# A change to a kernel

A Trainium2 kernel in raw Bass. Each change is traced through the code before it is run; then its result is given, and at the end why.

## The inputs

The reference program's inputs, by name, type and shape:

~~~text
L0_attn_a_X_embed: float32 [8, 512, 256]
L0_attn_a_Wq: float32 [256, 256]
L0_attn_a_bq: float32 [256]
L0_attn_a_Wk: float32 [256, 256]
L0_attn_a_bk: float32 [256]
L0_attn_a_Wv: float32 [256, 256]
L0_attn_a_bv: float32 [256]
L0_attn_a_Wo: float32 [256, 256]
L0_attn_a_bo: float32 [256]
L0_attn_b_W_qkv: float32 [256, 768]
L0_attn_b_b_qkv: float32 [768]
L0_attn_b_W_out: float32 [256, 256]
L0_attn_b_b_out: float32 [256]
L0_attn_b_rel_bias: float32 [513, 16]
L0_ffn_Wg: float32 [256, 8]
L0_ffn_Ws1: float32 [256, 512]
L0_ffn_Ws3: float32 [256, 512]
L0_ffn_Ws2: float32 [512, 256]
L0_ffn_We1: float32 [8, 256, 512]
L0_ffn_We3: float32 [8, 256, 512]
L0_ffn_We2: float32 [8, 512, 256]
~~~

## The kernel

This version passes the check below. Parts that the changes do not touch are left out, as marked.

~~~python
import concourse.bass as bass
from concourse import mybir
from contextlib import ExitStack
F32 = mybir.dt.float32
F32R = mybir.dt.float32r
ALU = mybir.AluOpType
ACT = mybir.ActivationFunctionType
AX = mybir.AxisListType
P = 128
D = 256
KD = D // P
HEADS = 16
DH = D // HEADS
T = 4096
TILES = T // P
EPS = 1e-5
def wait(eng, sem, value):
    if not isinstance(value, int) or value > 0:
        eng.wait_ge(sem, value)
def wait_apart(eng, sem, value):
    wait(eng, sem, value)
    if not isinstance(value, int):
        eng.nop(nofuse=True)
def build_attention_a(nc, x_in, Wq, bq, Wk, bk, Wv, bv, Wo, bo, x_out, v_d, rs_d, slot_rows, ext_sb, ext_d):
    HT = 4
    R = P // HT
    L = R * HEADS
    G = 4
    EXT_COPIES = P // TILES
    SCALE = 1.0 / D
    with ExitStack() as ctx:
        def sb(name, shape, dt=F32):
            return ctx.enter_context(nc.sbuf_tensor("aa_" + name, shape, dt))
        def pb(name):
            return ctx.enter_context(nc.psum_tensor("aa_" + name, [P, 512], F32))
# ... lines 36 to 39 left out
        ident = sb("ident", [P, P])
        ident_r = sb("ident_r", [P, P], F32R)
        w_qkv = sb("w_qkv", [P, KD, 3 * D])
        w_o = sb("w_o", [P, KD, D])
        b_qkv = sb("b_qkv", [P, 3 * D])
# ... lines 45 to 50 left out
        xn = sb("xn", [P, 2, D])
        xn_T = sb("xn_T", [P, 2, KD, P])
        qk = sb("qk", [P, 2, 2 * D])
        v_t = sb("v_t", [P, 2, D])
        parts = sb("parts", [P, 2, HEADS, 8, DH])
        qk_T = sb("qk_T", [P, 2, HT, HEADS, R], F32R)
        k_T = sb("k_T", [P, 2, HT, HEADS * R], F32R)
        neg_max = sb("neg_max", [P, 8])
        e_t = sb("e_t", [P, G, HT, L])
        den = sb("den", [P, G, HT])
        inv = sb("inv", [P, G, HT])
        rs_sb = sb("rs_sb", [P, L])
        rs_t = sb("rs_t", [P, 2, HEADS])
        v_p = sb("v_p", [P, 2, D])
        x_p = sb("x_p", [P, 2, D])
        xb = sb("xb", [P, 2, D])
# ... lines 67 to 74 stand in the diff
        blank_zeroed = sem("blank_zeroed")
        blank_ready = sem("blank_ready")
        blanks_filled = sem("blanks_filled")
        ext_stored = sem("ext_stored")
        w_loaded = sem("w_loaded")
        wq_scaled = sem("wq_scaled")
        ident_zeroed = sem("ident_zeroed")
        ident_ready = sem("ident_ready")
# ... lines 83 to 88 left out
        xn_T_ready = sem("xn_T_ready")
        qk_ps = sem("qk_ps")
        v_ps = sem("v_ps")
        qk_ready = sem("qk_ready")
        v_ready = sem("v_ready")
# ... lines 94 to 97 left out
        t_by_act = sem("t_by_act")
        t_by_dve = sem("t_by_dve")
# ... lines 100 to 103 left out
        exp_done = sem("exp_done")
# ... lines 105 to 114 left out
        y_ready = sem("y_ready")
        y_stored = [sem(f"y_stored{p}") for p in range(2)]
        block = ctx.enter_context(nc.Block())
        def run(eng, step):
            step(0, 0, 0)
            step(1, 1, 0)
            with eng.Fori(1, TILES // 2) as h:
                step(2 * h, 0, h)
                step(2 * h + 1, 1, h)
        def has(i, back):
            return not isinstance(i, int) or i >= back
        PE_R = {1: -2, 5: -1, 9: 0, 13: 1}
        PE_OT, PE_WO, PE_XT, PE_QK, PE_V = 0, 3, 5, (11, 13), 14
        PE_T = {6: 0, 7: 1, 9: 2, 10: 3}
        ACT_OT, ACT_RS, ACT_XT = 0, 3, 4
        ACT_T = {5: 0, 8: 2}
        DVE_INV = {3: -1, 7: 0, 11: 1, 15: 2}
        DVE_Y, DVE_STATS, DVE_QK, DVE_V = 4, 9, 13, 15
        DVE_T = {8: 1, 11: 3}
        @block.sync
        def _(sp):
            def load_x(j, p, h):
                tile = j % TILES if isinstance(j, int) else sp.snap(j % TILES, min_val=0, max_val=TILES - 1)
                wait(sp, xn_ready, j - 1)
                sp.dma_start(x_t[:, p, :], x_in[bass.ts(tile, P), :]).then_inc(x_loaded[p], 16)
            def store_v(j, p, h):
                wait(sp, v_ready, j + 1)
                sp.dma_start(v_d[bass.ts(j, P), :], v_t[:, p, :]).then_inc(v_stored[p], 16)
            def move_k(j, p, h):
                wait(sp, t_by_act, 2 * j + 2)
                wait(sp, t_by_dve, 2 * j + 2)
                wait(sp, s_done, 16 * (j - 1))
                sp.dma_start(k_T[0:64, p, :, :].bitcast(F32),
# ... lines 148 to 161 left out
            def store_y(j, p, h):
                wait(sp, y_ready, j + 1)
                sp.dma_start(x_out[bass.ts(j, P), :], y_t[:, p, :]).then_inc(y_stored[p], 16)
            for w, part in ((Wq, 0), (Wk, 1), (Wv, 2)):
                sp.dma_start(w_qkv[:, :, part * D:(part + 1) * D], w.rearrange("(k p) n -> p k n", p=P))\
                    .then_inc(w_loaded, 16)
            for b, part in ((bq, 0), (bk, 1), (bv, 2)):
                sp.dma_start(b_qkv[:, part * D:(part + 1) * D], b.partition_broadcast(P)).then_inc(w_loaded, 16)
            sp.dma_start(w_o[:], Wo.rearrange("(k p) n -> p k n", p=P)).then_inc(w_loaded, 16)
# ... lines 171 to 207 left out
        def _(pool):
# ... lines 209 to 212 left out
            nc.gpsimd.memset(ident[:], 0.0).then_inc(ident_zeroed, 1)
            pool.wait_ge(ident_zeroed, 1)
            nc.gpsimd.affine_select(out=ident[:], in_=ident[:], compare_op=ALU.not_equal, fill=1.0, base=0,
                                    pattern=[[-1, P]], channel_multiplier=1).then_inc(ident_ready, 1)
            pool.wait_ge(ident_ready, 1)
            nc.gpsimd.tensor_copy(ident_r[:], ident[:]).then_inc(ident_ready, 1)
            nc.gpsimd.memset(minus_half[:], -0.5).then_inc(ident_zeroed, 1)
            pool.wait_ge(ident_zeroed, 2)
            def normalise(j, p, h):
                wait_apart(pool, mv_done, j + 1)
                nc.gpsimd.tensor_scalar(rstd[:, p:p + 1], mean_var[:, p, 1:2], EPS, None, ALU.add)\
# ... lines 224 to 229 left out
                nc.gpsimd.tensor_scalar(xn[:, p, :], x_t[:, p, :], mean_var[:, p, 0:1], rstd[:, p:p + 1],
                                        ALU.subtract, ALU.mult).then_inc(xn_ready, 1)
            def split(j, p, h):
                wait(pool, qk_ready, j + 1)
                wait_apart(pool, t_ps, 4 * (j - 1))
                for m, hi, lo in ((0, slice(0, 2), slice(2, 4)), (1, slice(4, 8, 2), slice(5, 8, 2))):
                    src = qk[:, p, m * D:(m + 1) * D].rearrange("p (c x) -> p c x", x=DH).unsqueeze(1)\
# ... lines 237 to 240 left out
                for m, hi, lo in ((0, slice(0, 2), slice(2, 4)), (1, slice(4, 8, 2), slice(5, 8, 2))):
                    src = qk[:, p, m * D:(m + 1) * D].rearrange("p (c x) -> p c x", x=DH).unsqueeze(1)\
# ... lines 243 to 246 left out
            def weigh(j, p, h):
                wait(pool, post_loaded[p], 48 * (h + 1))
                wait(pool, y_ready, j - 1)
                nc.gpsimd.tensor_tensor(xb[:, p, :], x_p[:, p, :], b_o[:], ALU.add).then_inc(xb_ready, 1)
                wait(pool, ot_ps, j - 1)
                nc.gpsimd.tensor_tensor(o_t[:, p, :].rearrange("p (c x) -> p c x", x=DH),
# ... lines 253 to 259 left out
            normalise(2, 0, 1)
            split(1, 1, 0)
            def step(i, p, h):
                if has(i, 1):
                    weigh(i - 1, 1 - p, h - 1 + p)
                normalise(i + 3, 1 - p, h + 1 + p)
                split(i + 2, p, h + 1)
            run(pool, step)
# ... lines 268 to 281 stand in the diff
                wait(act, s_done, 16 * (j - 1))
                wait(act, k_T_moved[p], 16 * ((j - p) // 2) if isinstance(j, int) else k_moves(j, p))
                nc.scalar.activation(t_out(p, n), M[T_BANK[n]][:].rearrange("p (c e r) -> p c e r", c=4, e=HT), ACT.Copy)\
                    .then_inc(t_by_act, 1)
            def exp(i, p, g, e):
                n = 16 * i + 4 * g + e
                wait(act, max_done, n + 1)
# ... lines 289 to 295 stand in the diff
                wait(act, rs_stored, 16 * j)
                nc.scalar.activation(rs_sb[:].rearrange("p (r c) -> p r c", c=HEADS),
                                     RS[:].rearrange("p (c r) -> p r c", c=HEADS), ACT.Copy).then_inc(rs_copied, 1)
# ... lines 299 to 305 stand in the diff
            copy_xn_T(0, 0, 0)
            copy_xn_T(1, 1, 0)
            copy_t(0, 0, 0)
            copy_t(0, 0, 2)
            def step(i, p, h):
                for s in range(16):
                    exp(i, p, s // 4, s % 4)
                    if s == ACT_OT and has(i, 2):
                        copy_o_T(i - 2)
                    if s == ACT_RS and has(i, 1):
                        copy_rs(i - 1)
                    if s == ACT_XT:
                        copy_xn_T(i + 2, p, h + 1)
                    if s in ACT_T:
                        copy_t(i + 1, 1 - p, ACT_T[s])
# ... lines 321 to 325 left out
        def _(dve):
            def statistics(j, p):
                wait(dve, x_loaded[p], 16 * (j // 2 + 1) if isinstance(j, int) else 8 * (j - p) + 16)
                wait(dve, mv_done, j)
                nc.vector.bn_stats(stats[:], x_t[:, p, :]).then_inc(stats_done, 1)
                wait(dve, stats_done, j + 1)
                wait_apart(dve, xn_ready, j - 1)
                nc.vector.bn_aggr(mean_var[:, p, :], stats[:]).then_inc(mv_done, 1)
# ... lines 334 to 344 stand in the diff
                wait(dve, s_done, 16 * (j - 1))
                wait(dve, k_T_moved[p], 16 * (j // 2) if isinstance(j, int) else 8 * (j - p))
                nc.vector.tensor_copy(t_out(p, n), M[T_BANK[n]][:].rearrange("p (c e r) -> p c e r", c=4, e=HT))\
# ... lines 348 to 354 stand in the diff
                nc.vector.reciprocal(inv[:, gp, :], den[:, gp, :]).then_inc(inv_done, 1)
            def add_residual(j, p):
# ... lines 357 to 363 stand in the diff
            nc.vector.tensor_scalar(w_qkv[:, :, 0:D], w_qkv[:, :, 0:D], -SCALE, None, ALU.mult).then_inc(wq_scaled, 1)
            nc.vector.tensor_scalar(b_qkv[:, 0:D], b_qkv[:, 0:D], -SCALE, None, ALU.mult).then_inc(wq_scaled, 1)
            dve.wait_ge(wq_scaled, 2)
            statistics(0, 0)
            statistics(1, 1)
            add_qk(0, 0)
            add_v(0, 0)
            statistics(2, 0)
# ... lines 372 to 375 left out
            def step(i, p, h):
                for s in range(16):
# ... lines 378 to 380 left out
                    if s == DVE_Y and has(i, 2):
# ... lines 382 to 384 left out
                    if s == DVE_STATS:
                        statistics(i + 3, 1 - p)
                    if s == DVE_QK:
                        add_qk(i + 2, p)
                    if s == DVE_V:
                        add_v(i + 2, p)
            run(dve, step)
            invert(4 * TILES - 1, 3)
            add_residual(TILES - 2, 0)
            add_residual(TILES - 1, 1)
        @block.tensor
# ... lines 396 to 433 stand in the diff
                                               .bitcast(F32R), ident_r[:])
# ... lines 435 to 442 stand in the diff
                if g == 0:
                    wait(pe, rs_copied, i)
                for e in range(4):
                    last = nc.tensor.matmul(RS[e * R:(e + 1) * R, :], inv[:, g, e:e + 1].broadcast_to([P, R]),
                                            e_t[:, g, e, :], start=g == 0, stop=g == 3)
                last.then_inc(rs_done, 1)
            def transpose_o(j, p):
# ... lines 450 to 463 stand in the diff
            pe.wait_ge(wq_scaled, 2)
            pe.wait_ge(k_T_padded, 1)
            transpose_x(0, 0)
            transpose_x(1, 1)
            for j in range(2):
                for k in range(KD):
                    project_qk(j, j, k)
# ... lines 471 to 473 left out
            def step(i, p, h):
                for s in range(16):
# ... lines 476 to 481 left out
                    if s == PE_OT and has(i, 2):
                        transpose_o(i - 2, p)
                    if s == PE_WO and has(i, 2):
                        output(i - 2, p)
                    if s == PE_XT:
                        transpose_x(i + 2, p)
                    if s in PE_T:
                        transpose_parts(i + 1, 1 - p, PE_T[s])
                    if s in PE_QK:
                        project_qk(i + 2, p, PE_QK.index(s))
                    if s == PE_V:
# ... lines 493 to 503 left out
SEQ = 512
IB = SEQ // P
EXT = SEQ + P - 1 + SEQ - P
TOEP = 2 * SEQ - P
def build_bias_rows(nc, rel_bias, ext_sb):
    NR = 2 * MAX_REL + 1
    LO = EXT // 2 - MAX_REL
    with ExitStack() as ctx:
        def sb(name, shape):
            return ctx.enter_context(nc.sbuf_tensor("rb_" + name, shape, F32))
        def sem(name):
            return ctx.enter_context(nc.semaphore("rb_" + name))
# ... lines 516 to 559 left out
def build_attention_b(nc, x_in, W_qkv, b_qkv_d, W_out, b_out, x_out, ext_d):
    N = TILES
    with ExitStack() as ctx:
        def sb(name, shape, dt=F32):
            return ctx.enter_context(nc.sbuf_tensor("ab_" + name, shape, dt))
        def pb(name):
            return ctx.enter_context(nc.psum_tensor("ab_" + name, [P, 512], F32))
# ... lines 567 to 570 left out
        VW = 32
        ident_r = sb("ident_r", [P, P], F32R)
        ident = ident_r[:].bitcast(F32)
        w_qkv = sb("w_qkv", [P, KD, 3 * D])
        w_o = sb("w_o", [P, KD, D])
        b_qkv = sb("b_qkv", [P, 3 * D])
# ... lines 577 to 583 left out
        xn = sb("xn", [P, 2, D])
        xn_T = sb("xn_T", [P, 2, KD, P])
        qk = sb("qk", [P, 2 * D])
# ... lines 587 to 589 left out
        k_T = sb("k_T", [P, 2, HEADS // 2, SEQ], F32R)
        v_t = sb("v_t", [P, 2, IB, HEADS, VW])
        neg_max = sb("neg_max", [P, 8])
        e_t = sb("e_t", [P, 8, SEQ])
# ... lines 594 to 596 left out
        o_t = sb("o_t", [P, 2, D])
        o_T = sb("o_T", [P, KD, P])
        x_p = sb("x_p", [P, 2, D])
        y_t = sb("y_t", [P, 2, D])
        S = [pb(f"s{i}") for i in range(3)]
        ET = [pb(f"et{i}") for i in range(2)]
        O = pb("o")
        M = [pb(f"m{i}") for i in range(2)]
# ... lines 605 to 618 left out
        xn_T_ready = sem("xn_T_ready")
        qk_ps = sem("qk_ps")
        v_ps = sem("v_ps")
        qk_ready = sem("qk_ready")
        v_ready = sem("v_ready")
# ... lines 624 to 626 left out
        t_by_act = sem("t_by_act")
        t_by_dve = sem("t_by_dve")
# ... lines 629 to 632 left out
        exp_done = sem("exp_done")
# ... lines 634 to 645 left out
        y_ready = sem("y_ready")
# ... lines 647 to 656 left out
        def has(i, back):
            return not isinstance(i, int) or i >= back
        LAG = 5
        PE_QK, PE_OUT, PE_XT, PE_WO, PE_OT, PE_V = 1, 3, 5, 6, 8, 10
        PE_T = {10: 0, 12: 1, 13: 2, 15: 3}
        PE_PV, ACT_O = 11, 12
        ACT_OUT, ACT_XT = 2, 3
        ACT_T = {9: 0, 12: 2, 14: 3}
        DVE_STATS, DVE_QK, DVE_Y, DVE_O, DVE_V, DVE_T1 = 1, 3, 7, 8, 10, 13
        def group_of(s, first):
            return (s - first) // 4 if (s - first) % 4 == 0 else None
        def in_prologue(j):
            return isinstance(j, int) and j < AHEAD
        def qk_of(j):
            return e_T[:, 0, 0, :, :].rearrange("p c t -> p (c t)") if in_prologue(j) and j % 2 else qk[:]
        def parts_of(j):
            lent = e_t[:, 0:4, :].rearrange("p (m a) (b x) -> p m (a b x)", m=2, x=DH)\
# ... lines 674 to 687 left out
        def _(sp):
            def load_x(j, k):
                tile = j % N if isinstance(j, int) else sp.snap(j % N, min_val=0, max_val=N - 1)
                wait(sp, xn_ready, j - 1)
                sp.dma_start(x_t[:, k % 2, :], x_in[bass.ts(tile, P), :]).then_inc(x_loaded[k % 2], 16)
            def move_q(j, k):
                wait_apart(sp, t_by_act, 3 * j + 1)
                wait_apart(sp, t_by_dve, j + 1)
# ... lines 696 to 700 left out
            def load_xp(i, k):
                wait(sp, y_ready, i - 1)
                sp.dma_start(x_p[:, k % 2, :], x_in[bass.ts(i, P), :]).then_inc(xp_loaded[k % 2], 16)
            def store_y(j, k):
                wait(sp, y_ready, j + 1)
                sp.dma_start(x_out[bass.ts(j, P), :], y_t[:, k % 2, :]).then_inc(y_stored[k % 2], 16)
            sp.dma_start(w_qkv[:], W_qkv.rearrange("(k p) n -> p k n", p=P)).then_inc(w_loaded, 16)
            sp.dma_start(b_qkv[:], b_qkv_d.partition_broadcast(P)).then_inc(w_loaded, 16)
            sp.dma_start(w_o[:], W_out.rearrange("(k p) n -> p k n", p=P)).then_inc(w_loaded, 16)
# ... lines 710 to 719 left out
            def step(i, k):
                if not isinstance(i, int) or i + 1 < N:
# ... lines 722 to 735 left out
        def _(pool):
            unity = o_t[:, 0, 0:P]
            nc.gpsimd.memset(unity, 0.0).then_inc(ident_zeroed, 1)
            nc.gpsimd.memset(minus_half[:], -0.5).then_inc(ident_zeroed, 1)
            nc.gpsimd.memset(v_t[:], 0.0).then_inc(v_cleared, 1)
# ... lines 741 to 746 left out
            nc.gpsimd.memset(v_t[:].rearrange("p b i h w -> p (b i h) w")[:, :, DH:DH + 1], 1.0).then_inc(v_ones, 1)
            def normalise(j, k):
                p = k % 2
                wait_apart(pool, mv_done, j + 1)
                nc.gpsimd.tensor_scalar(rstd[:, p:p + 1], mean_var[:, p, 1:2], EPS, None, ALU.add)\
# ... lines 752 to 757 left out
                nc.gpsimd.tensor_scalar(xn[:, p, :], x_t[:, p, :], mean_var[:, p, 0:1], rstd[:, p:p + 1],
                                        ALU.subtract, ALU.mult).then_inc(xn_ready, 1)
            def split(j):
                wait(pool, qk_ready, j + 1)
# ... lines 762 to 770 left out
            def add_bias(i, k):
                wait(pool, xp_loaded[k % 2], own(i, k))
                nc.gpsimd.tensor_tensor(x_p[:, k % 2, :], x_p[:, k % 2, :], b_o[:], ALU.add).then_inc(xb_ready, 1)
# ... lines 774 to 787 left out
        def t_out(n, k):
            at, pairs = k % IB * P, slice(n % 2 * 4, n % 2 * 4 + 4)
            return q_T[:, pairs, at:at + P] if n < 2 else k_T[:, k // IB % 2, pairs, at:at + P]
        def t_out_free(j, k, n):
            return 16 * (j - IB) + 1 if n < 2 else 16 * (j - k % IB - IB)
        T_BANK = [0, 1, 0, 1]
        OT = M[0]
        OUT_T, WO = [M[1][:, 0:D]] * 2
        def XT(j):
            return (S[0] if in_prologue(j) else M[0])[:, 0:D]
        def QK(j):
            return (S[1] if in_prologue(j) else M[0])[:]
        def V(j):
            return (S[2] if in_prologue(j) else M[1])[:, 0:D]
# ... lines 802 to 804 left out
        def _(act):
            def copy_xn_T(j, k):
                wait(act, xt_ps, j + 1)
                wait(act, v_ps, j - 1)
                nc.scalar.activation(xn_T[:, k % 2, :, :], XT(j).rearrange("p (k t) -> p k t", k=KD), ACT.Copy)\
                    .then_inc(xn_T_ready, 1)
            def copy_t(j, k, n):
                wait(act, t_ps, 4 * j + n + 1)
                wait(act, s_done, t_out_free(j, k, n))
                nc.scalar.activation(t_out(n, k), psum_heads(M[T_BANK[n]][:]), ACT.Copy).then_inc(t_by_act, 1)
            def exp(i, s):
                wait(act, max_done, 16 * i + s + 1)
                q = s % 8
                nc.scalar.activation(e_t[:, q, :], e_t[:, q, :], ACT.Exp, bias=neg_max[:, q:q + 1], scale=-1.0)\
                    .then_inc(exp_done, 1)
            def copy_et(i, s):
# ... lines 821 to 824 left out
                nc.scalar.activation(e_T[:, g % 2, s % 4, :, :], psum_heads(ET[0][:]), ACT.Copy).then_inc(et_by_act, 1)
            def copy_o(i, g, k):
# ... lines 827 to 829 left out
                nc.scalar.activation(o_sb[:, (k + g // 4) % 2, g % 4, :], O[:, 0:P], ACT.Copy).then_inc(o_copied, 1)
            def copy_o_T(j):
                wait(act, oT_ps, j + 1)
                wait(act, wo_ps, j)
                nc.scalar.activation(o_T[:], OUT_T.rearrange("p (k t) -> p k t", k=KD), ACT.Copy)\
# ... lines 835 to 842 left out
            def step(i, k):
                for s in range(16):
# ... lines 845 to 852 left out
                    if s == ACT_XT:
                        copy_xn_T(i + AHEAD + 1, k + AHEAD + 1)
                    if s in ACT_T:
                        copy_t(i + AHEAD, k + AHEAD, ACT_T[s])
# ... lines 857 to 864 left out
        def _(dve):
# ... lines 866 to 872 left out
            def add_qk(j):
                wait(dve, qk_ps, j + 1)
                wait(dve, parts_ready, 2 * (j - 1) if in_prologue(j) else 2 * j)
                nc.vector.tensor_tensor(qk_of(j), QK(j), b_qkv[:, 0:2 * D], ALU.add).then_inc(qk_ready, 1)
            def add_v(j, k):
                wait(dve, v_ps, j + 1)
                wait(dve, pv_done, 4 * (j - k % IB - IB))
                nc.vector.tensor_tensor(v_t[:, k // IB % 2, k % IB, :, 0:DH],
                                        V(j).rearrange("p (h x) -> p h x", x=DH),
                                        b_qkv[:, 2 * D:3 * D].rearrange("p (h x) -> p h x", x=DH), ALU.add)\
                    .then_inc(v_ready, 1)
            def copy_t(j, k, n):
                wait(dve, t_ps, 4 * j + n + 1)
                wait(dve, s_done, t_out_free(j, k, n))
                nc.vector.tensor_copy(t_out(n, k), psum_heads(M[T_BANK[n]][:])).then_inc(t_by_dve, 1)
            def add_bias(i, k, s):
# ... lines 889 to 892 left out
                nc.vector.tensor_tensor_reduce(out=e_t[:, s % 8, :], in0=S[(k * 16 + s) % 3][:],
                                               in1=toep[:, s, at:at + SEQ], scale=1.0, scalar=3.0e38, op0=ALU.add,
                                               op1=ALU.min, accum_out=neg_max[:, s % 8:s % 8 + 1])\
# ... lines 896 to 902 left out
            def divide(j, k):
                groups = OT[:].rearrange("p (h w) -> p h w", w=VW)
# ... lines 905 to 909 left out
                nc.vector.tensor_tensor(o_t[:, k % 2, :].rearrange("p (h x) -> p h x", x=DH), groups[:, :, 0:DH],
                                        rec[:].unsqueeze(2).broadcast_to([P, HEADS, DH]), ALU.mult)\
                    .then_inc(norm_done, 1)
            def add_residual(j, k):
# ... lines 914 to 916 left out
                nc.vector.tensor_tensor(y_t[:, k % 2, :], WO, x_p[:, k % 2, :], ALU.add)\
                    .then_inc(y_ready, 1)
# ... lines 919 to 921 left out
            nc.vector.tensor_scalar(w_qkv[:, :, 0:D], w_qkv[:, :, 0:D], -1.0 / DH ** 0.5, None, ALU.mult)\
                .then_inc(wq_scaled, 1)
            nc.vector.tensor_scalar(b_qkv[:, 0:D], b_qkv[:, 0:D], -1.0 / DH ** 0.5, None, ALU.mult)\
# ... lines 925 to 939 left out
            def step(i, k):
                for s in range(16):
                    if isinstance(i, int) and i == 0 and s % 4 == 0:
# ... lines 943 to 950 left out
                    if s == DVE_QK:
                        add_qk(i + AHEAD)
                    if s == DVE_V:
                        add_v(i + AHEAD, k + AHEAD)
                    if s == DVE_Y and has(i, 3):
                        add_residual(i - 3, k + BODY - 3)
                    if s == DVE_STATS:
# ... lines 958 to 966 left out
        def _(pe):
            def transpose_x(j, k):
                wait(pe, xn_ready, j + 1)
                if in_prologue(j):
                    wait(pe, xn_T_ready, j)
                elif isinstance(j, int) and j == AHEAD:
                    wait(pe, t_by_act, 3 * j - 1)
                else:
                    wait(pe, qk_ready, j)
                for c in range(KD):
                    last = nc.tensor.transpose(XT(j)[:, c * P:(c + 1) * P], xn[:, k % 2, c * P:(c + 1) * P], ident[:])
                last.then_inc(xt_ps, 1)
            def project_qk(j, k):
                wait(pe, xn_T_ready, j + 1)
                if in_prologue(j):
                    wait(pe, qk_ready, j)
                else:
                    wait(pe, t_by_act, 3 * j - 1)
                for c in range(KD):
                    last = nc.tensor.matmul(QK(j), xn_T[:, k % 2, c, :], w_qkv[:, c, 0:2 * D],
                                            start=c == 0, stop=c == KD - 1)
                last.then_inc(qk_ps, 1)
            def project_v(j, k):
                if in_prologue(j):
                    wait(pe, v_ready, j)
                else:
                    wait(pe, t_by_act, 3 * j)
                wait(pe, y_ready, j - AHEAD - 2)
                for c in range(KD):
                    last = nc.tensor.matmul(V(j), xn_T[:, k % 2, c, :], w_qkv[:, c, 2 * D:3 * D],
                                            start=c == 0, stop=c == KD - 1)
                last.then_inc(v_ps, 1)
            def transpose_parts(j, n):
                wait(pe, parts_ready, 2 * (j + 1))
                if in_prologue(j) and n < 2:
                    wait(pe, t_by_act, 3 * j - 1 + n)
                elif n == 0:
                    wait(pe, qk_ready, j + 1)
                    if not isinstance(j, int) or j >= AHEAD:
                        wait(pe, xn_T_ready, j + 2)
                    wait(pe, norm_done, j - AHEAD - 1)
                elif n == 1:
                    wait(pe, v_ready, j + 1)
                elif n == 2:
                    wait(pe, t_by_act, 3 * j + 1)
                else:
                    wait(pe, t_by_dve, j + 1)
                kind, unit = (F32, ident) if in_prologue(j) and j % 2 else (F32R, ident_r[:])
                for c in range(4):
                    m = n % 2 * 4 + c
                    last = nc.tensor.transpose(M[T_BANK[n]][:, c * P:(c + 1) * P].bitcast(kind),
# ... lines 1018 to 1020 left out
            def scores(i, k, s):
                n = 16 * i + s
                wait(pe, max_done, n - 1 if k == 0 and s < 2 else n - 2)
                if s == 0 and k % IB == 0:
                    wait(pe, t_by_act, 3 * (i + IB))
                    wait(pe, t_by_dve, i + IB)
                if s == 0:
                    wait(pe, q_moved[k % 2], 32 * (i // 2 + 1) if isinstance(i, int) else 16 * (i - k % 2) + 32)
                nc.tensor.matmul(S[(k * 16 + s) % 3][:], q_apart[:, k % 2, s, :],
                                 k_T[:, k // IB % 2, s // 2, :], start=True, stop=True).then_inc(s_done, 1)
            def transpose_e(i, s):
                n = 16 * i + s
                wait(pe, exp_done, n + 1)
                wait(pe, et_by_dve if s % 2 else et_by_act, 8 * i + s // 2)
                for c in range(IB):
                    last = nc.tensor.transpose(ET[s % 2][:, c * P:(c + 1) * P], e_t[:, s % 8, c * P:(c + 1) * P],
                                               ident[:])
                last.then_inc(et_ps, 1)
            def values(group, gk):
# ... lines 1040 to 1043 left out
                for c in range(IB):
                    for q in range(4):
                        last = nc.tensor.matmul(O[q * VW:(q + 1) * VW, 0:P], v_t[:, b, c, gk % 4 * 4 + q, :],
                                                e_T[:, gk % 2, q, c, :], start=c == 0, stop=c == IB - 1)
                last.then_inc(pv_done, 1)
            def transpose_o(j, k):
                wait(pe, o_copied, 4 * (j + 1))
                for g in range(HEADS // 4):
                    last = nc.tensor.transpose(OT[:, g * P:(g + 1) * P], o_sb[:, k % 2, g, :], ident[:])
                last.then_inc(ot_ps, 1)
            def transpose_out(j, k):
                wait(pe, norm_done, j + 1)
                for c in range(KD):
                    last = nc.tensor.transpose(OUT_T[:, c * P:(c + 1) * P], o_t[:, k % 2, c * P:(c + 1) * P],
                                               ident[:])
                last.then_inc(oT_ps, 1)
            def output(j):
                wait(pe, o_T_ready, j + 1)
                for c in range(KD):
                    last = nc.tensor.matmul(WO, o_T[:, c, :], w_o[:, c, :], start=c == 0, stop=c == KD - 1)
# ... lines 1064 to 1075 left out
            pe.wait_ge(xn_T_ready, AHEAD)
            pe.wait_ge(qk_ready, AHEAD)
            pe.wait_ge(v_ready, AHEAD)
            def step(i, k):
                m = i + AHEAD
                for s in range(16):
                    scores(i, k, s)
                    if s == PE_QK:
                        project_qk(m, k + AHEAD)
                    if s == PE_OUT and has(i, 3):
                        wait(pe, t_by_act, 3 * m)
                        transpose_out(i - 3, k + BODY - 3)
                    if s == PE_WO and has(i, 3):
                        output(i - 3)
                    if s == PE_OT and has(i, 2):
                        wait(pe, xn_T_ready, m + 2)
                        transpose_o(i - 2, k)
                    if s == PE_V:
                        project_v(m, k + AHEAD)
                    if s in PE_T:
                        transpose_parts(m, PE_T[s])
                    if s == PE_XT:
# ... lines 1098 to 1108 left out
            wait(pe, t_by_act, 3 * (N + AHEAD))
# ... lines 1110 to 1112 left out
            for j in range(N - 3, N):
                transpose_out(j, j)
                output(j)
                wait(pe, y_ready, j + 1)
# ... lines 1117 to 1126 left out
GT = 4
GROUPS = TILES // GT
ROW = D + 2
def build_ffn(nc, tag, x_in, Wg, Ws1, Ws3, Ws2, We1, We3, We2, x_out, rows_d):
    with ExitStack() as ctx:
        def sb(name, shape, dt=F32):
            return ctx.enter_context(nc.sbuf_tensor(tag + name, shape, dt))
        def sem(name):
            return ctx.enter_context(nc.semaphore(tag + name))
        ident = sb("ident", [P, P])
# ... lines 1137 to 1148 left out
        with ExitStack() as c1:
            def sb1(name, shape, dt=F32):
                return c1.enter_context(nc.sbuf_tensor(tag + name, shape, dt))
            def sem1(name):
                return c1.enter_context(nc.semaphore(tag + name))
# ... lines 1154 to 1161 left out
            xn = sb1("xn", [P, 2, GT, D])
            xn_T = sb1("xn_T", [P, 2, GT, KD, P])
            XT = [c1.enter_context(nc.psum_tensor(tag + f"xt{i}", [P, 512], F32)) for i in range(4)]
# ... lines 1165 to 1175 left out
            xn_T_ready = sem1("xn_T_ready")
# ... lines 1177 to 1202 left out
            def _(pool):
                nc.gpsimd.memset(ident[:], 0.0).then_inc(consts_ready, 1)
                nc.gpsimd.memset(minus_half[:], -0.5).then_inc(consts_ready, 1)
                pool.wait_ge(consts_ready, 2)
                nc.gpsimd.affine_select(out=ident[:], in_=ident[:], compare_op=ALU.not_equal, fill=1.0, base=0,
                                        pattern=[[-1, P]], channel_multiplier=1).then_inc(consts_ready, 1)
                def step(g, p):
                    wait_apart(pool, mv_done, GT * g + GT)
                    nc.gpsimd.tensor_scalar(rstd[:, p, :], mean_var[:, p, :, 1], EPS, None, ALU.add)\
# ... lines 1212 to 1221 left out
            def _(dve):
# ... lines 1223 to 1231 left out
                def normalise(g, r):
# ... lines 1233 to 1237 left out
                    for i in range(GT):
                        last = nc.vector.tensor_scalar(xn[:, p, i, :], x_t[:, r, i, :], mean_var[:, p, i, 0:1],
# ... lines 1240 to 1262 left out
            def _(act):
                def step(g, p, start=False):
# ... lines 1265 to 1267 left out
                    for q in range(2):
                        wait(act, xt_ps, 2 * g + q + 1)
                        wait(act, gl_ps, g - 1)
                        nc.scalar.activation(xn_T[:, p, 2 * q:2 * q + 2, :, :],
                                             XT[2 * p + q][:].rearrange("p (a k t) -> p a k t", a=2, k=KD), ACT.Copy)\
                            .then_inc(xn_T_ready, 1)
                    if not start:
                        copy_gl(g - 1, 1 - p)
                def copy_gl(g, p):
                    wait(act, gl_ps, g + 1)
                    wait(act, lt_ps, g - 1)
                    nc.scalar.activation(gl_sb[:, p, :], GL[p][0:E, :], ACT.Copy).then_inc(gl_copied, 1)
# ... lines 1280 to 1285 left out
                for whole, parts in ((s_up_whole, s_up), (s_down_whole, s_down)):
                    nc.scalar.activation(parts[0][:], whole[:], ACT.Copy).then_inc(s_high_ready, 1)
# ... lines 1288 to 1291 left out
            def _(pe):
                def transpose_xn(g, p):
                    wait(pe, xn_ready, g + 1)
                    for q in range(2):
                        wait(pe, xn_T_ready, 2 * g + q - 3)
# ... lines 1297 to 1301 left out
                def gate_logits(g, p):
                    wait(pe, xn_T_ready, 2 * g + 2)
# ... lines 1304 to 1334 left out
        with ExitStack() as c2:
            def sb2(name, shape, dt=F32):
                return c2.enter_context(nc.sbuf_tensor(tag + name, shape, dt))
            def sem2(name):
                return c2.enter_context(nc.semaphore(tag + name))
            def pb2(name):
                return c2.enter_context(nc.psum_tensor(tag + name, [P, 512], F32))
# ... lines 1342 to 1374 left out
            y_t = sb2("y_t", [P, 2, D])
            A = [pb2(f"a{i}") for i in range(2)]
            B = [pb2(f"b{i}") for i in range(2)]
            X = pb2("x")
# ... lines 1379 to 1401 left out
            y_ready = sem2("y_ready")
# ... lines 1403 to 1412 left out
            def _(sp):
# ... lines 1414 to 1416 left out
                def store_sum(t, p):
                    wait(sp, y_ready, t + 1)
                    sp.dma_start(x_out[bass.ts(t, P), :], x_r[:, p, :]).then_inc(x_r_stored[p], 16)
                def load_x(t, r):
# ... lines 1421 to 1426 left out
                    if not fixed:
                        wait_apart(sp, y_ready, passed)
# ... lines 1429 to 1451 left out
            def _(pool):
# ... lines 1453 to 1494 left out
                def add_y(t, r):
# ... lines 1496 to 1498 left out
                    wait(pool, y_ready, t + 1)
# ... lines 1500 to 1554 left out
            def _(dve):
# ... lines 1556 to 1581 left out
                nc.vector.tensor_tensor(mask[:], hot[:, 0, :, :], hot[:, 1, :, :], ALU.add).then_inc(mask_ready, 1)
# ... lines 1583 to 1634 left out
                def weigh_y(t, r):
                    wait(dve, y_ps, t + 1)
                    wait(dve, added, 16 * (t - TILES - 1))
                    nc.vector.tensor_scalar(y_t[:, r % 2, :], Y[r % 2][:, 0:D], x_t[:, r, 0, D + 1:ROW], None, ALU.mult)\
                        .then_inc(y_ready, 1)
                def add_residual(t, r):
# ... lines 1641 to 1643 left out
                    nc.vector.scalar_tensor_tensor(x_r[:, p, :], Y[p][:, 0:D], 1.0 / (1 + TOP), x_r[:, p, :],
                                                   ALU.mult, ALU.add).then_inc(y_ready, 1)
# ... lines 1646 to 1681 left out
            def _(pe):
# ... lines 1683 to 1718 left out
                def down(t, p, e):
                    wait(pe, hid_T_ready, t + 1)
                    wait(pe, y_ready, t - 1)
# ... lines 1722 to 1776 left out
def build_network(nc, x, a_w, b_w, f_w, out):
# ... lines 1778 to 1785 left out
    W_qkv, b_qkv, W_out, b_out, rel_bias = b_w
# ... lines 1787 to 1812 left out
~~~

## The check

Each version is built for the chip and then run in the instruction-level simulator with its race detector on. The run must end, and the outputs must be finite and agree with the reference within bounds. A version can fail by a data race, a semaphore race, a deadlock, NaN or inf, wrong values, a read of memory that it has not written, or a refusal by the build. The simulator fills memory that was never written with NaN and refuses most reads of bytes that still belong to an earlier tile. The race detector takes semaphore waits and drains, with what follows from them, as order. Queue order serves between TensorE's matmuls and transposes, except in the row-tile case below; on another engine it does not order a compute instruction's write after an earlier compute instruction's read, whatever the distance. It also counts as data races, when nothing orders them, two engines on one PSUM bank and 32-partition quadrant, reads included; two matmuls from different row tiles of one tiling mode into one bank and quadrant; and two Pool instructions in which different Q7 cores both read or both write the same 16 partitions, the cores being counted from each operand's start partition. A wait on an engine's compute instruction covers its earlier compute instructions. Most reads of SBUF or PSUM bytes last written under another tensor's name are refused, padding included.

## Change 1, to the kernel above

~~~diff
--- before.py
+++ after.py
@@ -67,8 +67,8 @@
         o_t = sb("o_t", [P, 2, D])
         o_T = sb("o_T", [P, KD, P])
         y_t = sb("y_t", [P, 2, D])
-        S = [pb(f"s{i}") for i in range(4)]
-        M = [pb(f"m{i}") for i in range(3)]
+        S = [pb(f"s{i}") for i in range(5)]
+        M = [pb(f"m{i}") for i in range(2)]
         RS = pb("rs")
         blank = sb("blank", [P, D + 2])
         blank_no = sb("blank_no", [P, 1], mybir.dt.int32)
@@ -268,14 +268,18 @@
             weigh(TILES - 1, 1, TILES // 2 - 1)
         def t_out(p, n):
             return qk_T[:, p, :, 4 * n:4 * n + 4, :].rearrange("p e c r -> p c e r")
-        T_BANK = [0, 2, 0, 1]
-        XT_BANK, QK_BANK, V_BANK, OT_BANK, WO_BANK = 1, 2, 0, 1, 1
+        T_BANK = [1, 0, 1, 0]
+        XT, OT, V = M[0][:, 0:D], M[0][:, 0:D], M[0][:, D:2 * D]
+        QK, WO = M[1][:], M[1][:, 0:D]
+        S_BANK = [0, 1, 2, 3, 0, 4, 1, 2, 0, 3, 4, 1, 0, 2, 3, 4]
+        def since(s):
+            return next(d for d in range(1, 17) if S_BANK[(s - d) % 16] == S_BANK[s])
         @block.scalar
         def _(act):
             def copy_xn_T(j, p, h):
                 wait(act, xt_ps, j + 1)
                 wait(act, v_ps, j - 1)
-                nc.scalar.activation(xn_T[:, p, :, :], M[XT_BANK][:, 0:D].rearrange("p (k t) -> p k t", k=KD),
+                nc.scalar.activation(xn_T[:, p, :, :], XT.rearrange("p (k t) -> p k t", k=KD),
                                      ACT.Copy).then_inc(xn_T_ready, 1)
             def copy_t(j, p, n):
                 wait(act, t_ps, 4 * j + n + 1)
@@ -289,7 +293,7 @@
                 if e == 0:
                     wait(act, rs_done, 4 * (i - 1) + g + 1)
                 shift = neg_max[:, 4 * (g % 2) + e:4 * (g % 2) + e + 1]
-                nc.scalar.activation(e_t[:, g, e, :], S[e][:], ACT.Exp, bias=shift,
+                nc.scalar.activation(e_t[:, g, e, :], S[S_BANK[4 * g + e]][:], ACT.Exp, bias=shift,
                                      scale=-1.0, accum_out=den[:, g, e:e + 1]).then_inc(exp_done, 1)
             def copy_rs(j):
                 wait(act, rs_done, 4 * (j + 1))
@@ -299,7 +303,7 @@
             def copy_o_T(j):
                 wait(act, ot_ps, j + 1)
                 wait(act, wo_ps, j)
-                nc.scalar.activation(o_T[:], M[OT_BANK][:, 0:D].rearrange("p (k t) -> p k t", k=KD), ACT.Copy)\
+                nc.scalar.activation(o_T[:], OT.rearrange("p (k t) -> p k t", k=KD), ACT.Copy)\
                     .then_inc(o_T_ready, 1)
             def k_moves(j, p):
                 return 8 * (j - p)
@@ -334,11 +338,11 @@
             def add_qk(j, p):
                 wait(dve, qk_ps, j + 1)
                 wait(dve, parts_ready, 2 * (j - 1))
-                nc.vector.tensor_tensor(qk[:, p, :], M[QK_BANK][:], b_qkv[:, 0:2 * D], ALU.add).then_inc(qk_ready, 1)
+                nc.vector.tensor_tensor(qk[:, p, :], QK, b_qkv[:, 0:2 * D], ALU.add).then_inc(qk_ready, 1)
             def add_v(j, p):
                 wait(dve, v_ps, j + 1)
                 wait(dve, v_stored[p], 16 * (j // 2) if isinstance(j, int) else 8 * (j - p))
-                nc.vector.tensor_tensor(v_t[:, p, :], M[V_BANK][:, 0:D], b_qkv[:, 2 * D:3 * D], ALU.add)\
+                nc.vector.tensor_tensor(v_t[:, p, :], V, b_qkv[:, 2 * D:3 * D], ALU.add)\
                     .then_inc(v_ready, 1)
             def copy_t(j, p, n):
                 wait(dve, t_ps, 4 * j + n + 1)
@@ -348,7 +352,7 @@
                     .then_inc(t_by_dve, 1)
             def maximum(i, g, e):
                 wait(dve, s_done, 16 * i + 4 * g + e + 1)
-                nc.vector.tensor_reduce(neg_max[:, 4 * (g % 2) + e:4 * (g % 2) + e + 1], S[e][:], AX.X, ALU.min)\
+                nc.vector.tensor_reduce(neg_max[:, 4 * (g % 2) + e:4 * (g % 2) + e + 1], S[S_BANK[4 * g + e]][:], AX.X, ALU.min)\
                     .then_inc(max_done, 1)
             def invert(group, gp):
                 wait(dve, exp_done, 4 * (group + 1))
@@ -357,7 +361,7 @@
                 wait(dve, wo_ps, j + 1)
                 wait(dve, xb_ready, j + 1)
                 wait(dve, y_stored[p], 16 * (j // 2) if isinstance(j, int) else 8 * (j - p))
-                nc.vector.tensor_tensor(y_t[:, p, :], M[WO_BANK][:, 0:D], xb[:, p, :], ALU.add).then_inc(y_ready, 1)
+                nc.vector.tensor_tensor(y_t[:, p, :], WO, xb[:, p, :], ALU.add).then_inc(y_ready, 1)
             nc.vector.memset(k_T[64:P, :, :, :].rearrange("p b e c -> p (b e c)").bitcast(F32), 0.0)\
                 .then_inc(k_T_padded, 1)
             dve.wait_ge(w_loaded, 8 * 16)
@@ -396,38 +400,41 @@
         def _(pe):
             def transpose_x(j, p):
                 wait(pe, xn_ready, j + 1)
-                wait(pe, y_ready, j - 3)
+                if not isinstance(j, int) or j >= 2:
+                    wait(pe, t_by_dve, 2 * (j - 1))
                 wait(pe, xn_T_ready, j)
                 for k in range(KD):
-                    last = nc.tensor.transpose(M[XT_BANK][:, k * P:(k + 1) * P], xn[:, p, k * P:(k + 1) * P], ident[:])
+                    last = nc.tensor.transpose(XT[:, k * P:(k + 1) * P], xn[:, p, k * P:(k + 1) * P], ident[:])
                 last.then_inc(xt_ps, 1)
             def project_qk(j, p, k):
                 if k == 0:
                     wait(pe, xn_T_ready, j + 1)
-                    wait(pe, t_by_dve, 2 * (j - 1) + 1 if not isinstance(j, int) or j >= 2 else 0)
+                    wait(pe, t_by_act, 2 * j if not isinstance(j, int) or j >= 2 else 0)
                     wait(pe, qk_ready, j)
-                product = nc.tensor.matmul(M[QK_BANK][:], xn_T[:, p, k, :], w_qkv[:, k, 0:2 * D],
+                product = nc.tensor.matmul(QK, xn_T[:, p, k, :], w_qkv[:, k, 0:2 * D],
                                            start=k == 0, stop=k == KD - 1)
                 if k == KD - 1:
                     product.then_inc(qk_ps, 1)
             def project_v(j, p):
-                wait(pe, t_by_act, 2 * j if not isinstance(j, int) or j >= 2 else 0)
+                wait(pe, t_by_dve, 2 * j if not isinstance(j, int) or j >= 2 else 0)
                 wait(pe, v_ready, j)
                 for k in range(KD):
-                    last = nc.tensor.matmul(M[V_BANK][:, 0:D], xn_T[:, p, k, :], w_qkv[:, k, 2 * D:3 * D],
+                    last = nc.tensor.matmul(V, xn_T[:, p, k, :], w_qkv[:, k, 2 * D:3 * D],
                                             start=k == 0, stop=k == KD - 1)
                 last.then_inc(v_ps, 1)
             def transpose_parts(j, p, n):
                 wait(pe, parts_ready, 2 * (j + 1))
                 start = isinstance(j, int) and j == 0
                 if n == 0:
+                    wait(pe, qk_ready, j + 1 + start)
+                    wait(pe, y_ready, j - 2)
+                elif n == 1:
+                    wait(pe, xn_T_ready, j + 2)
                     wait(pe, v_ready, j + 1 + start)
-                elif n == 1:
-                    wait(pe, qk_ready, j + 1 + start)
                 elif n == 2:
                     wait(pe, t_by_act, 2 * j + 1)
                 else:
-                    wait(pe, xn_T_ready, j + 2)
+                    wait(pe, t_by_dve, 2 * j + 1)
                 for c in range(4):
                     last = nc.tensor.transpose(M[T_BANK[n]][:, c * P:(c + 1) * P].bitcast(F32R),
                                                parts[:, p, 4 * n + c, :, :].rearrange("p a x -> p (a x)")
@@ -435,8 +442,8 @@
                 last.then_inc(t_ps, 1)
             def scores(i, p, g, e):
                 n = 16 * i + 4 * g + e
-                wait(pe, exp_done, n - 3)
-                nc.tensor.matmul(S[e][:], k_T[:, p, e, g * P:(g + 1) * P],
+                wait(pe, exp_done, n - since(4 * g + e) + 1)
+                nc.tensor.matmul(S[S_BANK[4 * g + e]][:], k_T[:, p, e, g * P:(g + 1) * P],
                                  qk_T[:, p, e, :, :].rearrange("p c r -> p (c r)"), start=True, stop=True).then_inc(s_done, 1)
             def row_sums(i, group, g):
                 wait(pe, inv_done, group + 1)
@@ -450,14 +457,16 @@
                 wait(pe, out_ready, j + 1)
                 if isinstance(j, int) and j >= TILES - 2:
                     wait(pe, t_by_dve, 2 * (TILES + 1))
-                    wait(pe, y_ready, j)
                 for k in range(KD):
-                    last = nc.tensor.transpose(M[OT_BANK][:, k * P:(k + 1) * P], o_t[:, p, k * P:(k + 1) * P], ident[:])
+                    last = nc.tensor.transpose(OT[:, k * P:(k + 1) * P], o_t[:, p, k * P:(k + 1) * P], ident[:])
                 last.then_inc(ot_ps, 1)
             def output(j, p):
                 wait(pe, o_T_ready, j + 1)
+                wait(pe, qk_ready, min(j + 4, TILES + 2) if isinstance(j, int) else j + 4)
+                if isinstance(j, int):
+                    wait(pe, y_ready, j)
                 for k in range(KD):
-                    last = nc.tensor.matmul(M[WO_BANK][:, 0:D], o_T[:, k, :], w_o[:, k, :],
+                    last = nc.tensor.matmul(WO, o_T[:, k, :], w_o[:, k, :],
                                             start=k == 0, stop=k == KD - 1)
                 last.then_inc(wo_ps, 1)
             pe.wait_ge(ident_ready, 2)
~~~

### Trace

1. Hunks in order.
- Allocation: `S` grows from 4 to 5 banks and `M` shrinks from 3 to 2; with `RS` the total stays 8.
- Maps: `T_BANK = [1, 0, 1, 0]`. `XT`, `OT` = M[0] columns 0:256, `V` = M[0] columns 256:512, `QK`, `WO` in M[1]. New `S_BANK` and `since`.
- ScalarE: `copy_xn_T`, `exp` and `copy_o_T` read the new names.
- VectorE: `add_qk`, `add_v`, `maximum` and `add_residual` likewise.
- TensorE: new waits in `transpose_x`, `project_qk`, `project_v`, `transpose_parts` and `scores`. `transpose_o` loses `wait(pe, y_ready, j)`. `output` gains `qk_ready` and, for an int j, `y_ready`.

2. Space and shapes. Eight one-bank tensors fill the 8 banks. `V` is 256 fp32 columns and `QK` 512, each within one 2 KiB bank. The operands keep their engines and dtypes.

3. Does the score rotation reuse a bank too early? Over s = 0..15, `since` gives 4, 6, 5, 5, 4, 6, 5, 5, 4, 6, 5, 5, 4, 6, 5, 5. For s=0 the wait is exp_done 16i-3, so exp 16i-4, the last user of S[0], has finished. For s=5 it is exp_done 16i, so exp 16i-1, last in S[4], has finished. The reader `maximum` precedes its exp through max_done. `neg_max` reuses a slot after 8 scores, and the largest distance is 6, so exp n-6 is complete before score n. The wait `wait(pe, exp_done, n - since(4 * g + e) + 1)` closes both questions.

4. Bank M[1] in a middle trip, PE step i: WO(i-2) at s=3, T0(i+1) at 6, T2 at 9, QK(i+2) at 11 and 13.
- WO follows the read of QK(i+1): `output` waits qk_ready j+4 = i+2, which is tile i+1's count.
- T0 waits y_ready j-2 = i-1, so WO(i-2) has been read.
- T2 waits t_by_act 2j+1, the T0 copy.
- QK waits t_by_act 2(i+2), both copies of tile i+1.
This bank is ordered in the steady state.

5. Bank M[0], same trip: OT(i-2) at s=0, XT(i+2) at 5, T1(i+1) at 7, T3 at 10, V(i+2) at 14.
- XT after the OT read: `output` at s=3 waited o_T_ready.
- T1 waits xn_T_ready i+3 and v_ready i+2.
- T3 waits t_by_dve 2j+1.
- V waits t_by_dve 2(i+2).
Can these waits be met? ScalarE reaches XT after exp s=4, and PE issues XT at s=5. T1 at s=7 needs that copy. VectorE copies T1 at its s=8 and T3 at 11, before V at 14. No cycle appears.

6. Does OT(i-2) at s=0 follow the read of V(i+1)? V(i+1) is written at PE s=14 of step i-1 and read by `add_v` at VectorE s=15. `transpose_o` waits only `out_ready, j + 1`. The score wait at s=15 is exp_done 16i-5, and at s=0 it is exp_done 16i-3, reaching back to maximum s=12 of step i-1. `add_v` comes later in VectorE's queue. The first printed wait naming that read is `wait(pe, v_ready, j + 1 + start)` in T1, at s=7. Different columns do not help: the Trainium skill's PSUM page has TensorE writes and VectorE reads collide by bank and quadrant, even at disjoint columns. Lines 476 to 481 and the sync queue's order are left out and could add an edge; no printed line does.

7. Is XT at s=5 open to the same read? VectorE inverts group 4i-1 at s=3 of step i, after `add_v` of step i-1. If the omitted lines put row_sums at `PE_R` 5 before XT, inv_done orders it. The printed score wait at s=5, exp_done 16i, reaches maximum s=15, which may still precede `add_v`. This one is left open.

8. The prologue, with numbers. PE issues `transpose_x(0, 0)`, then `transpose_x(1, 1)` after xn_T_ready 1, writing XT(1) into M[0]. ScalarE's `copy_xn_T(1, 1, 0)` then waits xt_ps 2 and v_ps 0, and reads M[0]. PE goes on to `project_qk(0, 0, k)`, which waits xn_T_ready 1, already met, with t_by_act 0 and qk_ready 0.

`project_v(0, 0)` waits t_by_dve 0 (`else 0`) and v_ready 0, so nothing. It writes `V`, now in M[0]. If it is called inside `for j in range(2)`, no wait puts it after the read of XT(1). Only `project_qk(1, 1, 0)` waits xn_T_ready 2, one trip later. The call's line is among 471 to 473. Three lines suit one `project_v` in the j loop followed by a loop over `transpose_parts(0, 0, n)`, but they are not printed. The base had XT in M[1] and V in M[0], so this pair was in separate banks.

9. Rest of the prologue. V(1) waits v_ready 1. T0(0) waits qk_ready 2. T1(0) waits xn_T_ready 2 and v_ready 2. T2(0) and T3(0) wait for the copies of T0(0) and T1(0). These are ordered. XT(2) waits t_by_dve 2, the copies of tile 0.

10. Epilogue. OT(TILES-2) waits t_by_dve 2(TILES+1), which does not by itself cover `add_v(TILES+1)`. The final row sums would if they came before it, because `invert(4 * TILES - 1, 3)` follows `run(dve, step)`, but those calls are not printed. `output` waits qk_ready TILES+2 and y_ready j, so the WO buffer is safe. OT(TILES-1) follows OT(TILES-2)'s copy because the preceding `output` waited o_T_ready, provided the calls alternate.

11. Weighing. Values would probably stay right, since the colliding accesses use disjoint columns, and no wait cycle shows. At least two pairs in M[0] lack a printed order: V(0) against ScalarE's read of XT(1) in the prologue, met first, and OT(i-2) against VectorE's read of V(i+1) from step 2 on. Merging V into the bank of XT and OT brought both. The forecast is a PSUM bank conflict reported as a data race; the remaining doubt lies in the omitted call order.

Verdict before the run: it fails with a data race (chance of passing: 15 in 100).

### Result

The version failed with a data race.

~~~text
PsumBankConflict: PSUM bank conflict (core 0): Activation READ(aa_m0) and the earlier PE WRITE(aa_m0) both use PSUM bank 5, partitions 0-31, and nothing orders them: the earlier instruction is PE instruction #13 and engine Activation is only synchronized with PE instructions through #9.
Prior Instruction I-1314 :  PE Matmult out=[dt.float32@aa_m0_set+256:[[512, 128], [1, 256]]] in=[dt.float32@aa_w_qkv_set+1280:[[1536, 128], [1, 256]], dt.float32@aa_xn_T_set+128:[[512, 128], [1, 128]]] start_tensor_calc=False stop_tensor_calc=True tile_size=(128, 128) tile_position=(0, 0)  update:S[aa_v_ps]++1
Current Instruction I-528 : ACT Activation wait:S[aa_xt_ps]>=2 out=[dt.float32@aa_xn_T_set+256:[[512, 128], [1, 256]]] in=[dt.float32@aa_m0_set:[[512, 128], [1, 256]], 0, 1, 0] func=ActivationFunctionType.Copy  update:S[aa_xn_T_ready]++1
~~~

## Trying a fix

Step 8 found it: PE #13 is `project_v(0, 0)`, k=1, writing `aa_m0_set+256`; `copy_xn_T(1, 1, 0)` reads `aa_m0` after xt_ps>=2, covering PE only through #9. V(0) needs xn_T_ready 2. Step 6 shows the same slip against `add_v`, and step 7 leaves one open; v_ready waits order both.

~~~diff
--- before.py
+++ after.py
@@ -403,4 +403,5 @@
                 if not isinstance(j, int) or j >= 2:
                     wait(pe, t_by_dve, 2 * (j - 1))
+                    wait(pe, v_ready, j)
                 wait(pe, xn_T_ready, j)
                 for k in range(KD):
@@ -418,4 +419,6 @@
             def project_v(j, p):
                 wait(pe, t_by_dve, 2 * j if not isinstance(j, int) or j >= 2 else 0)
+                if isinstance(j, int) and j < 2:
+                    wait(pe, xn_T_ready, 2)
                 wait(pe, v_ready, j)
                 for k in range(KD):
@@ -456,4 +459,5 @@
             def transpose_o(j, p):
                 wait(pe, out_ready, j + 1)
+                wait(pe, v_ready, min(j + 4, TILES + 2) if isinstance(j, int) else j + 4)
                 if isinstance(j, int) and j >= TILES - 2:
                     wait(pe, t_by_dve, 2 * (TILES + 1))
~~~

V(0) now follows both XT copies, and OT(i-2) and XT(i+2) follow the read of V(i+1). Neither XT copy needs V(0), and T1 already waits for the count i+2 that OT now takes earlier, so no cycle shows. The cap TILES+2 keeps the last OT satisfiable if every tile has one V increment. The remaining risk is a left-out call order or an untried later bank pair. Chance of passing: 82 in 100.

The patched version passed the check.

The check finds no race in the patched version, on the simulator only; the patched version was not run on a chip. The patch cures V(0) and keeps the packing. It gives up V(0)'s overlap with the copy of XT(1), and any overlap of OT with `add_v` that the left-out lines allowed. Both `v_ready` hunks are unproven singly. In `transpose_x` that wait adds no order at XT(2), which T1(0) already covers, or at the tiles after XT(3), which `transpose_o` covers.

## Why change 1 failed

The rule comes from the check: two engines on one PSUM bank and quadrant need an order, even at disjoint columns. Before the change `XT` was in M[1] and `V` in M[0], so separate banks protected the pair and no wait was needed.

A run on the chip can go wrong when the two overlap: the Trainium skill's PSUM page measures PSUM_COLLISION and wrong read data for a TensorE write against a ScalarE read, disjoint columns included. No chip run is shown.

The trace in hindsight. Step 8 decided it. It rested on a left-out call order; #9 to #13 fits two QK matmuls followed directly by V(0), so the result settles that doubt.

Step 8, "Only `project_qk(1, 1, 0)` waits xn_T_ready 2": T1(0) also waits `xn_T_ready, j + 2` = 2, as step 9 says; both come after V(0).

Step 11, "Values would probably stay right, since the colliding accesses use disjoint columns": on the chip, the PSUM page gives wrong data to colliding readers at disjoint columns too.

Step 6's second pair, OT(i-2) against the read of V(i+1), was never reported, since the first run stopped at V(0) and the patched version orders it by v_ready j + 4 = i + 2. Step 7's doubt is closed there by `wait(pe, v_ready, j)`. Whether left-out lines already ordered either pair is not shown.

To carry over. When a change packs PSUM buffers from different banks into one, check every pair of accesses by different engines to that bank and one 32-partition quadrant, reads against reads and the prologue included. Each pair needs an order from waits or drains, or from what follows from them, since disjoint columns do not separate them. Look first at waits that evaluate to 0 for the first tiles.
